# A change to a kernel

A Trainium2 kernel in raw Bass. Each change is traced through the code before it is run; then its result is given, and at the end why.

## The inputs

From the reference program:

~~~python
kernel_name = 'mk_conv_seq_d2_conv_nchw64_60dc70'
~~~

The reference program's inputs, by name, type and shape:

~~~text
x: float32 [2, 64, 512, 512]
L0_conv_conv_w: float32 [64, 64]
L0_conv_conv_b: float32 [64]
L0_conv_ln_w: float32 [64]
L0_conv_ln_b: float32 [64]
L1_conv_w1: float32 [64, 64, 20, 20]
~~~

## The kernel

This version passes the check below. Parts that the changes do not touch are left out, as marked.

~~~python
import numpy as np
import concourse.bass as bass
from concourse import mybir
from contextlib import ExitStack
N = 512
C = 64
NIMG = 2 * C
LOW = 259
MAIN = 256
REM = LOW - MAIN
TAPS = 8
CH = 4
BAND = 67
WIN = 96
RG = 16
NRG = NIMG // RG
MODES = 20
KC = 2 * MODES
UP = 66
RING = 16
PRE = 10
BIAS_ROW = 96
TINY = 1e-25
KEEP = 129
WIDE = 2 * KEEP
FREQ = MODES + 1
SB = 2 * FREQ
HALF = FREQ
OUTS = 4
SIZE = 46000
FIFTH = 80
GM = 8
def constants():
    rec_lo = np.array([0.23037781330885523, 0.7148465705525415, 0.6308807679295904, -0.02798376941698385,
                       -0.18703481171888114, 0.030841381835986965, 0.032883011666982945,
                       -0.010597401784997278], np.float32).astype(np.float64)
    lo = rec_lo
    hi = (rec_lo * np.array([-1.0, 1.0] * 4))[::-1]
# ... lines 39 to 71 left out
    dft_w = np.stack([np.cos(a * pos[:, :, None] * k), np.sin(a * pos[:, :, None] * k)], 2)
    dft_w = dft_w.transpose(1, 0, 2, 3).reshape(128, CH, KC)
    dft_h = np.zeros((128, CH, 2, MODES, WIN))
    for k2 in range(MODES):
        ang = a * pos[:, :, None] * k
        sh = a * (k + k2)
# ... lines 78 to 92 left out
def stacked(v):
    bits = v.astype(np.float32).view(np.uint32)
    high = ((bits + 0x800) & np.uint32(0xFFFFF000)).view(np.float32).astype(np.float64)
    low = v - high
    gap = np.zeros((1, v.shape[1]))
    return np.concatenate([high, low[:HALF], gap, high, low[HALF:], gap])
def gauss():
    x = np.arange(-4, 5, dtype=np.float64)
    g = np.exp(-0.5 * x * x)
    return g / g.sum()
def up_start(m):
    return [0, 64, 129, LOW - UP][m]
def build(nc, x, conv_wt, conv_b, ln_w, ln_b, w_modes, k, out):
    fp32 = mybir.dt.float32
    ALU = mybir.AluOpType
    ACT = mybir.ActivationFunctionType
    AX = mybir.AxisListType
# ... lines 110 to 112 left out
    low_dram = nc.dram_tensor("low_scratch", (NIMG, LOW + 2, LOW), fp32).ap()
    f_dram = nc.dram_tensor("f_scratch", (N, KC, NIMG), fp32).ap()
    m_dram = nc.dram_tensor("m_scratch", (MODES, MODES, 2, C), fp32).ap()
    mb_dram = nc.dram_tensor("mb_scratch", (2, MODES, MODES, 2, C), fp32).ap()
    ctx = ExitStack()
    with ctx:
        sem = lambda name: ctx.enter_context(nc.semaphore(name))
        arena_t = ctx.enter_context(nc.sbuf_tensor("arena", [128, SIZE], fp32))
        upr = ctx.enter_context(nc.sbuf_tensor("upr", [128, CH, 128], f32r))
        rh = [ctx.enter_context(nc.sbuf_tensor(f"rh{i}", [128, CH, 2, 128], f32r)) for i in range(2)]
        rl = [ctx.enter_context(nc.sbuf_tensor(f"rl{i}", [128, CH, 2, 128], f32r)) for i in range(2)]
        hsyn = ctx.enter_context(nc.sbuf_tensor("hsyn", [128, N], f32r))
        wsyn = ctx.enter_context(nc.sbuf_tensor("wsyn", [128, WIDE], f32r))
        blk = [ctx.enter_context(nc.sbuf_tensor(f"blk{i}", [128, 2, 64], f32r)) for i in range(2)]
        ust = [ctx.enter_context(nc.sbuf_tensor(f"ust{i}", [128, N], f32r)) for i in range(2)]
        psum = ctx.enter_context(nc.psum_tensor("banks", [128, 8, 512], fp32))
        top = [0]
        def carve(*shape):
            n = int(np.prod(shape))
            v = arena_t[:, top[0]:top[0] + n]
            top[0] += n + n % 2
            assert top[0] <= SIZE, top[0]
            if len(shape) == 1:
                return v
            names = "abcd"[:len(shape)]
            return v.rearrange(f"p ({' '.join(names)}) -> p {' '.join(names)}",
                               **{c: s for c, s in zip(names[1:], shape[1:])})
        def spread(ap, dims):
            return bass.AP(tensor=ap.tensor, offset=ap.offset, ap=[ap.ap[0]] + [list(d) for d in dims])
# ... lines 142 to 150 left out
        dft_w = carve(CH, KC)
# ... lines 152 to 177 left out
        tt = [carve(CH, 2, 128) for _ in range(2)]
        fs = [carve(2, 128) for _ in range(2)]
        p2_top = top[0]
        dft_h = carve(CH, 2, MODES, WIN)
        top[0] = keep_top
        ft = carve(CH, KC * 128)
# ... lines 184 to 186 left out
        xm, xn, sp, sm = (carve(MODES, MODES) for _ in range(4))
        assert top[0] <= p2_top
        top[0] = p2_top
        pair = [carve(400) for _ in range(2)]
        pmix = carve(400, 2)
        diag = [carve(10, 512) for _ in range(2)]
# ... lines 193 to 200 left out
        bb = carve(SB, NIMG)
        assert top[0] <= p2_top
        top[0] = keep_top + 2800
        hilo = carve(SB, NIMG)
# ... lines 205 to 239 left out
        upper_added = sem("upper_added")
        added = sem("added")
        y_done = sem("y_done")
        squared = sem("squared")
        summed = sem("summed")
        std_done = sem("std_done")
        rstd_done = sem("rstd_done")
        vn_done = sem("vn_done")
        vb_done = sem("vb_done")
        t_done = sem("t_done")
        f_done = sem("f_done")
        f_copied = sem("f_copied")
        f_out = [sem(f"f_out{i}") for i in range(2)]
        tail_in = sem("tail_in")
        ft_in = [sem(f"ft_in{i}") for i in range(CH)]
        spec = sem("spec")
        flip = sem("flip")
        pair_in = sem("pair_in")
        pm = sem("pm")
        w_in = [sem(f"w_in{i}") for i in range(5)]
        mode_done = sem("mode_done")
        diag_done = sem("diag_done")
        diag_out = [sem(f"diag_out{i}") for i in range(2)]
        syn_in = sem("syn_in")
        bb_zero = sem("bb_zero")
        mb_out = sem("mb_out")
        bb_in = sem("bb_in")
        split = sem("split")
        tables = sem("tables")
        ust_done = sem("ust_done")
        mk_in = sem("mk_in")
        chan = sem("chan")
        blk_done = sem("blk_done")
        u_done = sem("u_done")
        u_copied = sem("u_copied")
        o_done = sem("o_done")
        ov_done = sem("ov_done")
        oa_done = sem("oa_done")
        o_out = [sem(f"o_out{i}") for i in range(OUTS)]
        NCONST = 12
        GROUPS = N // 2
        ITER = GROUPS // 4
        MIXES = GROUPS - 4
        def on(n, end=GROUPS):
            return not isinstance(n, int) or 0 <= n < end
        bank = lambda b: psum[:, b, :]
        block = ctx.enter_context(nc.Block())
        def upper(h):
            j = ((h * 2 + 1) * LOW + N) // (2 * N)
            return j % RING, (j + 1) % RING
        def rev(t, kind):
            if kind == 0:
                return bass.AP(tensor=t.tensor, offset=t.offset + MODES - 1, ap=[t.ap[0], [-1, MODES - 1]])
            if kind == 1:
                return bass.AP(tensor=t.tensor, offset=t.offset + MODES * (MODES - 1), ap=[t.ap[0], [-MODES, MODES - 1], [1, 1]])
            return bass.AP(tensor=t.tensor, offset=t.offset + MODES * MODES - 1, ap=[t.ap[0], [-MODES, MODES - 1], [-1, MODES - 1]])
        @block.sync
        def _(sp_):
            for dst, src in ((dwt_h, k["dwt_h"]), (dwt_w, k["dwt_w"]), (up_w, k["up_w"]), (up_h, k["up_h"]),
                             (dft_w, k["dft_w"])):
                n = src.shape[1]
                sp_.dma_start(arena_t[:, dst.offset:dst.offset + n], src).then_inc(const_in, 16)
            sp_.dma_start(arena_t[0:6 * RG, dwt_rem.offset:dwt_rem.offset + 2 * RG * REM], k["dwt_rem"]).then_inc(const_in, 16)
            for half in range(2):
                sp_.dma_start(wt[64 * half:64 * half + 64, :], conv_wt).then_inc(const_in, 16)
            for dst, src in ((lnw_bc, ln_w), (lnb_bc, ln_b), (cb_bc, conv_b)):
                sp_.dma_start(dst, bass.AP(tensor=src.tensor, offset=0, ap=[[0, 128], [1, C]])).then_inc(const_in, 16)
            sp_.dma_start(acol, bass.AP(tensor=ln_w.tensor, offset=0, ap=[[1, C], [0, 2], [1, 1]])).then_inc(const_in, 16)
            for g in range(NRG):
# ... lines 309 to 312 left out
            def image(n, s, wait):
                if wait is not None:
                    sp_.wait_ge(z_done, wait)
                sp_.dma_start(xs[s], x[bass.ds(n, 1), :, :].rearrange("a (m p) w -> p (a m) w", p=128)).then_inc(x_in[s], 16)
                sp_.dma_start(out[bass.ds(n, 1), :, KEEP:N - KEEP].rearrange("a (m p) w -> p (a m) w", p=128), zero)\
                   .then_inc(zero_out, 16)
# ... lines 319 to 324 left out
                sp_.wait_ge(low_out[s], 16 * NIMG // 2)
                sp_.wait_ge(r_out[s], 3 * 16 * NRG // 2)
            sp_.wait_ge(zero_out, 16 * NIMG)
            sp_.dma_start(pre, low_dram[:, 0:PRE - 1, :]).then_inc(pre_in, 16)
            sp_.dma_start(xt[0], x[:, 0:4, :]).then_inc(xt_in[0], 16)
            sp_.dma_start(srow[0], low_dram[:, PRE - 1:PRE + 1, :]).then_inc(srow_in[0], 16)
            sp_.dma_start(xt[1], x[:, 4:8, :]).then_inc(xt_in[1], 16)
            sp_.dma_start(srow[1], low_dram[:, PRE + 1:PRE + 3, :]).then_inc(srow_in[1], 16)
            sp_.dma_start(arena_t[:, dft_h.offset:dft_h.offset + CH * 2 * MODES * WIN], k["dft_h"]).then_inc(tail_in, 16)
            def rows(i):
                for q in range(4):
                    n = i * 4 + q
                    s = q // 2
                    if on(n - 5):
                        sp_.wait_ge(f_copied, n - 4)
                        sp_.dma_start(f_dram[bass.ds(n * 2 - 10, 2), :, :].rearrange("h k c -> k h c"), fs[1 - q % 2][0:KC, :, :])\
                           .then_inc(f_out[1 - q % 2], 16)
                    if q % 2 and on(n + 4):
                        sp_.wait_ge(y_done, n + 1)
                        sp_.dma_start(xt[s], x[:, bass.ds(i * 8 + (8 + 4 * s), 4), :]).then_inc(xt_in[s], 16)
                    if q % 2 and on(n + 4, MIXES):
                        sp_.wait_ge(mixed, n + (PRE + 1))
                        sp_.dma_start(srow[s], low_dram[:, bass.ds(i * 4 + (PRE + 3 + 2 * s), 2), :]).then_inc(srow_in[s], 16)
            rows(0)
            rows(1)
            with sp_.Fori(2, ITER - 2) as i:
                rows(i)
            rows(ITER - 2)
            rows(ITER - 1)
            rows(ITER)
            rows(ITER + 1)
            for s in range(2):
                sp_.wait_ge(f_out[s], 16 * GROUPS // 2)
            for m in range(CH):
                sp_.dma_start(ft[:, m, :], f_dram[128 * m:128 * m + 128, :, :].rearrange("h k c -> h (k c)")).then_inc(ft_in[m], 16)
            sp_.wait_ge(spec, 1)
            for v in range(3):
                sp_.dma_start(w_ring[v], w_modes[:, FIFTH * v:FIFTH * v + FIFTH, :]).then_inc(w_in[v], 16)
            for dst, src in ((stage, k["syn_h"]), (stage_w, k["syn_w"])):
                sp_.dma_start(dst, src).then_inc(syn_in, 16)
            sp_.wait_ge(flip, 7)
            for s, src in ((0, sp), (1, sm)):
                for b in range(2):
                    v = src.rearrange("p a b -> p (a b)")
                    sp_.dma_start(pair[b][64 * s:64 * s + 64, :], v[b:b + 127:2, :]).then_inc(pair_in, 16)
            for v in range(5):
                sp_.wait_ge(diag_done, 10 * (v + 1))
                if v < 2:
                    sp_.dma_start(w_ring[v], w_modes[:, FIFTH * (v + 3):FIFTH * (v + 4), :]).then_inc(w_in[v + 3], 16)
                for e in range(GM):
                    dst = m_dram.rearrange("a c b o -> (a c) b o")[FIFTH * v + e:FIFTH * v + FIFTH:GM, :, :].rearrange("g b o -> b g o")
                    sp_.dma_start(dst, diag[v % 2][2 * e:2 * e + 2, :, C * e:C * e + C]).then_inc(diag_out[v % 2], 16)
            sp_.wait_ge(diag_out[0], 16 * GM * 3)
            sp_.wait_ge(diag_out[1], 16 * GM * 2)
            sp_.dma_start(mk[0:100, :, :].rearrange("p a o -> p (a o)"),
                          m_dram.rearrange("a (c r) b o -> (a c) (r b o)", r=4)).then_inc(mk_in, 16)
            sp_.wait_ge(chan, 13)
            for sign, src in enumerate((mbl[0], mneg)):
                sp_.dma_start(mb_dram[sign:sign + 1].rearrange("s a (c r) b o -> (s a c) (r b o)", r=4),
                              src[0:100, :, :].rearrange("p a o -> p (a o)")).then_inc(mb_out, 16)
            sp_.wait_ge(mb_out, 32)
            sp_.wait_ge(bb_zero, 1)
            for even, odd in ((0, HALF), (2 * HALF, 64 + HALF), (64, 64 + 2 * HALF)):
                for ga, gb, sh in ((0, 0, 0), (1, 1, 0), (1, 0, 1), (0, 1, 1)):
                    p, c = (odd if ga else even) + sh, FREQ * gb + sh
                    sp_.dma_start(bb[p:p + MODES, c:c + MODES, :],
                                  mb_dram[min(ga + gb + sh, 1)].rearrange("a c b o -> c a (b o)")).then_inc(bb_in, 16)
            def store(n, s):
                sp_.wait_ge(ov_done, n + 1)
                sp_.wait_ge(oa_done, n + 1)
                dst = out[bass.ds(n, 1), :, :].rearrange("a (m p) w -> p (a m) w", p=128)
                for e in range(2):
                    sp_.dma_start(dst[:, :, e * (N - KEEP):e * (N - KEEP) + KEEP], ot[s][:, :, KEEP * e:KEEP * e + KEEP])\
                       .then_inc(o_out[s], 16)
            with sp_.Fori(0, NIMG // OUTS) as i:
                for s in range(OUTS):
# ... lines 401 to 404 left out
        def _(pool):
            pool.memset(zero, 0.0).then_inc(zeroed, 1)
            pool.memset(wmix, 0.0).then_inc(zeroed, 1)
            for s in range(2):
                pool.memset(rh[s][:, :, :, :].bitcast(fp32), 0.0).then_inc(zeroed, 1)
                pool.memset(rl[s][:, :, :, :].bitcast(fp32), 0.0).then_inc(zeroed, 1)
            pool.memset(eps, 1e-5).then_inc(zeroed, 1)
            for g in range(NRG):
                s = g % 2
                pool.wait_ge(r_rec, g + 1)
                if g >= 2:
                    pool.wait_ge(r_out[s], 48 * (g // 2))
                pool.tensor_tensor(low[s][0:48, 0, :], num[s][0:48, 0, :], rec[s][0:48, 0, :], ALU.mult).then_inc(r_low, 1)
            def product(n, s, reuse):
                pool.wait_ge(rec_done, n + 1)
                if reuse is not None:
                    pool.wait_ge(low_out[s], reuse)
                pool.tensor_tensor(low[s], num[s], rec[s], ALU.mult).then_inc(low_done, 1)
            for s in range(2):
                pool.wait_ge(r_out[s], 24 * NRG)
            product(0, 0, None)
            product(1, 1, None)
            with pool.Fori(1, NIMG // 2) as i:
                product(i * 2, 0, i * 16)
                product(i * 2 + 1, 1, i * 16)
            def window(i):
                for q in range(4):
                    n = i * 4 + q
                    if on(n - 2):
                        v = yp[(q - 2) % 4]
                        pool.wait_ge(rstd_done, n - 1)
                        wide = v.rearrange("p t (o b) -> p t o b", b=2)
                        pool.tensor_tensor(wide, wide, spread(rstd[q % 2], [(2, 8), (0, C), (1, 2)]), ALU.mult).then_inc(vn_done, 1)
                        pool.wait_ge(vn_done, n - 1)
                        pool.tensor_tensor(v, v, spread(lnq, [(0, 8), (1, 128)]), ALU.add).then_inc(vb_done, 1)
            window(0)
            window(1)
            with pool.Fori(2, ITER - 1) as i:
                window(i)
            window(ITER - 1)
            window(ITER)
            pool.wait_ge(pair_in, 64)
            pool.memset(bb, 0.0).then_inc(bb_zero, 1)
            for s in range(2):
                pool.memset(blk[s][:, :, 3 * HALF:].bitcast(fp32), 0.0).then_inc(bb_zero, 1)
            pool.wait_ge(split, 3)
            def block_of(n, s, first=False):
                if not first:
                    pool.wait_ge(u_done, n - 1)
                one = hilo[:, :, bass.ds(n, 1)]
                src = lambda dims: bass.AP(tensor=one.tensor, offset=one.offset, ap=[one.ap[0]] + dims)
                pool.tensor_copy(blk[s][:, :, 0:SB], src([[0, 2], [NIMG, SB]])).then_inc(blk_done, 1)
                pool.tensor_copy(blk[s][:, :, SB:3 * HALF], src([[NIMG * HALF, 2], [NIMG, HALF]])).then_inc(blk_done, 1)
            block_of(0, 0, True)
            block_of(1, 1, True)
            with pool.Fori(1, NIMG // 2) as i:
                block_of(i * 2, 0)
                block_of(i * 2 + 1, 1)
        @block.scalar
        def _(act):
            for g in range(NRG + 1):
                if g < NRG:
                    s = g % 2
                    act.wait_ge(r_z, g + 1)
                    if g >= 2:
                        act.wait_ge(r_f, g - 1)
                    act.activation(zrem[s].rearrange("p m f n -> p (m f n)"), psum[:, s, 0:CH * 96], ACT.Copy).then_inc(r_zc, 1)
                if g >= 1:
                    n = g - 1
                    s = n % 2
                    act.wait_ge(r_f, n + 1)
                    if n >= 2:
                        act.wait_ge(r_nd, 2 * (n - 1))
                    act.activation(hl[s][0:48, 0, :], psum[0:48, 6 + s, 0:LOW], ACT.Copy).then_inc(r_sq, 1)
                    act.activation(sqa[s][0:48, 0, :], psum[0:48, 4 + s, 0:LOW], ACT.Square, scale=10.0).then_inc(r_sq, 1)
                    act.activation(sqb[s][0:48, 0, :], psum[0:48, 6 + s, 0:LOW], ACT.Square, scale=10.0).then_inc(r_sq, 1)
                    act.wait_ge(r_low, n + 1)
                    dst = low_dram[RG * n:RG * n + RG, :, :]
                    act.dma_start(dst[:, MAIN:LOW, :], low[s][0:48, 0, :]).then_inc(r_out[s], 16)
                    for extra in range(2):
                        act.dma_start(dst[:, LOW + extra:LOW + extra + 1, :], low[s][2:48:REM, 0:1, :]).then_inc(r_out[s], 16)
            act.wait_ge(r_nd, 2 * NRG)
            def copy_z(n, s, first=False):
                for m in range(CH):
                    act.wait_ge(z_done, n * 4 + (m + 1))
                    if not first and m == 0:
                        act.wait_ge(lhhl_done, n - 1)
                    act.activation(zs[s][:, m, :], bank(m), ACT.Copy).then_inc(z_copied, 1)
            def squares(n, s, first=False):
                act.wait_ge(lhhl_done, n + 1)
                if not first:
                    act.wait_ge(nd_done, n * 2 - 2)
                act.activation(hl[s], psum[:, 6:8, 0:LOW], ACT.Copy).then_inc(sq_done, 1)
                act.activation(sqa[s], psum[:, 4:6, 0:LOW], ACT.Square, scale=10.0).then_inc(sq_done, 1)
                act.activation(sqb[s], psum[:, 6:8, 0:LOW], ACT.Square, scale=10.0).then_inc(sq_done, 1)
            def store_low(n, s):
                act.wait_ge(low_done, n + 1)
                act.dma_start(low_dram[bass.ds(n, 1), 0:MAIN, :].rearrange("a (t p) w -> p (a t) w", p=128), low[s])\
                   .then_inc(low_out[s], 16)
# ... lines 504 to 527 left out
            def high(row, pair_n, s, half, b):
                act.wait_ge(mixed, row + 1)
                if on(pair_n - 2):
                    act.wait_ge(upped, pair_n - 1)
                act.activation(rh[s][0:UP, :, half, :], psum[0:UP, b, :].rearrange("p (m c) -> p m c", c=128), ACT.Copy)\
                    .then_inc(rhi, 1)
            def ring_pair(pair_n, reuse=None):
                act.wait_ge(upped, pair_n + 1)
                if reuse is not None:
                    act.wait_ge(added, reuse)
                both = psum[:, 5:7, :].rearrange("p k (m r c) -> p (k m) r c", r=2, c=128)
                for r in range(2):
                    slot = (pair_n * 2 + r) % RING
                    act.activation(ring[:, bass.ds(slot, 1), :].rearrange("p a (m c) -> p (a m) c", c=128), both[:, :, r, :], ACT.Copy)\
                        .then_inc(ringed, 1)
# ... lines 543 to 547 left out
            ring_pair(PRE // 2 - 1)
            def window(i):
                for q in range(4):
                    n = i * 4 + q
                    s = q % 2
                    reuse = i * 4 - 4 if on(n - 8) else None
                    if on(n - 5):
                        act.wait_ge(f_done, n - 4)
                        if on(n - 7):
                            act.wait_ge(f_out[1 - s], (i * 2 + (q - 5) // 2) * 16)
                        act.activation(fs[1 - s][0:KC, :, :].rearrange("p h c -> p (h c)"), psum[0:KC, 7, 0:256], ACT.Copy).then_inc(f_copied, 1)
                    if on(n, MIXES):
                        high(n + PRE, (PRE + 2 * (q // 2)) // 2 + i * 2, 1 - q // 2, s, 4)
                    if on(n - 2):
                        act.wait_ge(summed, n - 1)
                        if on(n - 4):
                            act.wait_ge(rstd_done, n - 3)
                        act.activation(std[s], var[s], ACT.Sqrt, bias=eps, scale=1.0 / C).then_inc(std_done, 1)
                    if on(n - 1):
                        act.wait_ge(added, n)
                        if on(n - 3):
                            act.wait_ge(summed, n - 2)
                        act.activation(sq[1 - s], yp[(q - 1) % 4], ACT.Square).then_inc(squared, 1)
                    if q == 2 and on(n, MIXES):
                        ring_pair(i * 2 + PRE // 2, reuse)
                    if q == 0 and on(n - 4, MIXES):
                        ring_pair(i * 2 + PRE // 2 - 1, reuse)
                    if on(n - 3):
                        act.wait_ge(vb_done, n - 2)
                        if on(n - 5):
                            act.wait_ge(f_done, n - 4)
                        act.activation(tt[1 - s].rearrange("p m h c -> p (m h c)"), yp[(q - 3) % 4].rearrange("p a c -> p (a c)"), ACT.Relu)\
                            .then_inc(t_done, 1)
            window(0)
            window(1)
            with act.Fori(2, ITER - 1) as i:
                window(i)
            window(ITER - 1)
            window(ITER)
            window(ITER + 1)
            for g in range(50):
                act.wait_ge(mode_done, g + 1)
                v = g // 10
                if v >= 2 and g % 10 == 0:
                    act.wait_ge(diag_out[v % 2], 16 * GM * (v // 2))
                act.activation(diag[v % 2][0:16, g % 10, :], psum[0:16, g % 4, :], ACT.Copy).then_inc(diag_done, 1)
            act.wait_ge(syn_in, 32)
            act.activation(hsyn[:, :], stage, ACT.Copy).then_inc(tables, 1)
            act.activation(wsyn[:, :], stage_w, ACT.Copy).then_inc(tables, 1)
            act.wait_ge(bb_in, 16 * 12)
            act.activation(hilo[:, SB // 2:, :].bitcast(f32r), bb[:, SB // 2:, :], ACT.Copy).then_inc(split, 1)
            def high_of(n, s):
                act.wait_ge(u_done, n + 1)
                if not (isinstance(n, int) and n < 2):
                    act.wait_ge(o_done, n * 2 - 2)
                act.activation(ust[s][:, :], psum[:, s, :], ACT.Copy).then_inc(u_copied, 1)
            def lower(n, s, round_):
                act.wait_ge(o_done, n * 2 + 2)
                if round_ is not None:
                    act.wait_ge(o_out[s], round_ * 32)
                act.activation(ot[s][:, 2:4, :], psum[:, 4:6, 0:WIDE], ACT.Copy).then_inc(oa_done, 1)
            high_of(0, 0)
            high_of(1, 1)
# ... lines 611 to 622 left out
        def _(dve):
# ... lines 624 to 653 left out
            def gate(n, s, lh, hl_v, sa, sb, nu, de, re, squares, nd, done, count, reuse):
                dve.wait_ge(squares, n * 3 + 3)
                if reuse is not None:
                    dve.wait_ge(reuse[0], reuse[1])
                dve.tensor_tensor(nu, lh, hl_v, ALU.add).then_inc(nd, 1)
                dve.scalar_tensor_tensor(de, sa, 1.0 + 1e-6, sb, ALU.add, ALU.add).then_inc(nd, 1)
                dve.wait_ge(nd, n * 2 + 2)
                dve.reciprocal(re, de).then_inc(done, 1)
# ... lines 662 to 667 left out
            def image(n, s, reuse=True):
                gate(n, s, psum[:, 4:6, 0:LOW], hl[s], sqa[s], sqb[s], num[s], den[s], rec[s],
                     sq_done, nd_done, rec_done, n, (low_done, n - 1) if reuse else None)
# ... lines 671 to 677 left out
            def low_part(row, s, half, b):
                dve.wait_ge(rhi, row + 2)
                dve.tensor_tensor(rl[s][0:UP, :, half, :], psum[0:UP, b, :].rearrange("p (m c) -> p m c", c=128),
                                  rh[s][0:UP, :, half, :].bitcast(fp32), ALU.subtract).then_inc(rlo, 1)
            for r in range(PRE):
                low_part(r, r // 2 % 2, r % 2, r % 4)
            def invert(n, s):
                if on(n - 2, GROUPS):
                    dve.wait_ge(std_done, n - 1)
                    if on(n - 4):
                        dve.wait_ge(vn_done, n - 3)
                    dve.reciprocal(rstd[s], std[s]).then_inc(rstd_done, 1)
            def add_row(q, h, hh, slot, f, base):
                o = yp[q].rearrange("p (m h) c -> p m h c", h=2)[:, :, hh, :]
                return dve.scalar_tensor_tensor(
                    o, ring[:, bass.ds(slot, 1), :].rearrange("p a (m c) -> p (a m) c", c=128),
                    up_h[:, bass.ds(h, 1), f:f + 1].rearrange("p a b -> p (a b)"), o if base is None else base[:, :, hh, :],
                    ALU.mult, ALU.add)
            def window(i):
                for q in range(4):
                    n = i * 4 + q
                    s = q % 2
                    if on(n, MIXES):
                        low_part(n + PRE, 1 - q // 2, s, 4)
                    if on(n):
                        dve.wait_ge(y_done, n + 1)
                        dve.wait_ge(ringed, i * 4 + (8, 8, 8, 10)[q])
                        if on(n - 4):
                            dve.wait_ge(t_done, n - 3)
                        y = psum[:, 2 * s:2 * s + 2, :].rearrange("p k (m h c) -> p (k m) h c", h=2, c=128)
                        for hh in range(2):
                            h = n * 2 + hh
                            add_row(q, h, hh, upper(h)[0], 0, y).then_inc(upper_added, 1)
                            if hh == 0:
                                invert(n, s)
                        for hh in range(2):
                            h = n * 2 + hh
                            dve.wait_ge(upper_added, n * 2 + 1 + hh)
                            last = add_row(q, h, hh, upper(h)[1], 1, None)
                        last.then_inc(added, 1)
                    else:
                        invert(n, s)
                    if on(n - 1):
                        dve.wait_ge(squared, n)
                        if on(n - 3):
                            dve.wait_ge(std_done, n - 2)
                        dve.tensor_reduce(var[1 - s], sq[1 - s].rearrange("p t (o b) -> p t b o", b=2), axis=AX.X, op=ALU.add)\
                           .then_inc(summed, 1)
            window(0)
            window(1)
            with dve.Fori(2, ITER - 1) as i:
                window(i)
            window(ITER - 1)
            window(ITER)
            dve.wait_ge(spec, 1)
            flat = xm.rearrange("p a b -> p (a b)")
            dve.tensor_scalar(flat, psum[:, 0, 0:400], acol, None, ALU.mult).then_inc(flip, 1)
            dve.wait_ge(flip, 1)
            dve.tensor_copy(xn[:, 0, 0:1], xm[:, 0, 0:1]).then_inc(flip, 1)
            dve.tensor_copy(xn[:, 0, 1:], rev(xm, 0)).then_inc(flip, 1)
            dve.tensor_copy(xn[:, 1:, 0:1], rev(xm, 1)).then_inc(flip, 1)
            dve.tensor_copy(xn[:, 1:, 1:], rev(xm, 2)).then_inc(flip, 1)
            dve.wait_ge(flip, 5)
            dve.tensor_tensor(sp, xm, xn, ALU.add).then_inc(flip, 1)
            dve.tensor_tensor(sm, xm, xn, ALU.subtract).then_inc(flip, 1)
            dve.wait_ge(pair_in, 64)
            for b in range(2):
                dve.tensor_scalar(pmix[:, :, b], pair[1 - b], 0.5 * (1 - near), None, ALU.mult).then_inc(pm, 1)
            dve.wait_ge(pm, 2)
            for b in range(2):
                dve.scalar_tensor_tensor(pmix[:, :, b], pair[b], 0.5 * near, pmix[:, :, b], ALU.mult, ALU.add).then_inc(pm, 1)
            dve.wait_ge(mk_in, 16)
            dve.tensor_copy(mpad[0:100, :, 4:4 + C], mk[0:100]).then_inc(chan, 1)
            dve.tensor_copy(mpad[0:100, :, 0:4], spread(mk[0:100, :, 0:1], [(C, 8), (0, 4)])).then_inc(chan, 1)
            dve.tensor_copy(mpad[0:100, :, 4 + C:8 + C], spread(mk[0:100, :, C - 1:C], [(C, 8), (0, 4)])).then_inc(chan, 1)
            dve.wait_ge(chan, 3)
            dve.tensor_scalar(mbl[0][0:100], mpad[0:100, :, 0:C], g9[0], None, ALU.mult).then_inc(chan, 1)
            for t in range(1, 9):
                dve.wait_ge(chan, 3 + t)
                dve.scalar_tensor_tensor(mbl[t % 2][0:100], mpad[0:100, :, t:t + C], g9[t], mbl[1 - t % 2][0:100], ALU.mult, ALU.add)\
                   .then_inc(chan, 1)
            dve.wait_ge(chan, 12)
            dve.tensor_scalar(mneg[0:100], mbl[0][0:100], -1.0, None, ALU.mult).then_inc(chan, 1)
            dve.wait_ge(bb_in, 16 * 12)
            dve.tensor_copy(hilo[:, 0:SB // 2, :].bitcast(f32r), bb[:, 0:SB // 2, :]).then_inc(split, 1)
            dve.wait_ge(split, 2)
            lows = slice(64, 64 + SB)
            dve.tensor_tensor(hilo[lows], bb[lows], hilo[lows], ALU.subtract).then_inc(split, 1)
            def low_of(n, s):
                dve.wait_ge(u_copied, n + 1)
                dve.tensor_tensor(ust[s][lows, :], psum[lows, s, :], ust[s][lows, :].bitcast(fp32), ALU.subtract)\
                   .then_inc(ust_done, 1)
            def upper_half(n, s, round_):
                dve.wait_ge(o_done, n * 2 + 1)
                if round_ is not None:
                    dve.wait_ge(o_out[s], round_ * 32)
                dve.tensor_copy(ot[s][:, 0:2, :], psum[:, 2:4, 0:WIDE]).then_inc(ov_done, 1)
# ... lines 775 to 788 left out
        def _(pe):
            pe.wait_ge(const_in, 16 * NCONST)
            for g in range(NRG + 1):
                if g < NRG:
# ... lines 793 to 796 left out
                    for m in range(CH):
                        last = pe.matmul(psum[:, s, 96 * m:96 * m + 96], xrem[s][0:6 * RG, 128 * m:128 * m + 128],
                                         dwt_rem[0:6 * RG, :, :].rearrange("p f n -> p (f n)"), start=True, stop=True)
                    last.then_inc(r_z, 1)
                if g >= 1:
                    n = g - 1
# ... lines 803 to 807 left out
                    for f in range(2):
                        for m in range(CH):
                            ws = min(64 * m, LOW - WIN)
                            last = pe.matmul(psum[0:48, 4 + 2 * f + s, ws:ws + WIN], zrem[s][:, m, 1 - f, :],
                                             dwt_w[:, m, f, :], start=(m == 0), stop=(m == CH - 1), skip_group_check=True)
                    last.then_inc(r_f, 1)
            pe.wait_ge(r_zc, NRG)
            pe.wait_ge(r_sq, 3 * NRG)
            pe.wait_ge(r_nd, 2 * NRG)
            def along_h(n, s, xcount, first=False):
                pe.wait_ge(x_in[s], xcount)
                for c in range(CH):
                    if not first:
                        pe.wait_ge(z_copied, n * 4 + (c - 3))
                    o = psum[:, c, :].rearrange("p (f n) -> p f n", f=2)
                    for m in range(CH):
                        w = min(BAND, MAIN - 64 * m)
                        last = pe.matmul(o[:, :, 64 * m:64 * m + w], xs[s][:, m, 128 * c:128 * c + 128],
                                         dwt_h[:, m, :, 0:w], start=(m == 0), stop=(m == CH - 1), skip_group_check=True)
                    last.then_inc(z_done, 1)
            def along_w(n, s, first=False):
# ... lines 829 to 832 left out
                for f in range(2):
                    for t in range(2):
                        for m in range(CH):
                            ws = min(64 * m, LOW - WIN)
                            at = MAIN * (1 - f) + 128 * t
                            last = pe.matmul(psum[:, 4 + 2 * f + t, ws:ws + WIN], zs[s][:, m, at:at + 128],
                                             dwt_w[:, m, f, :], start=(m == 0), stop=(m == CH - 1), skip_group_check=True)
                last.then_inc(lhhl_done, 1)
            along_h(0, 0, 16, True)
            along_h(1, 1, 16)
# ... lines 843 to 856 left out
            def mix(tile, row, b):
                for m in range(CH):
                    last = pe.matmul(psum[0:UP, b, 128 * m:128 * m + 128], tile[:, row, up_start(m):up_start(m) + UP],
                                     wmix, start=True, stop=True)
                last.then_inc(mixed, 1)
            def upsample(p, s):
                pe.wait_ge(rlo, p * 2 + 2)
                if on(p - 1):
                    pe.wait_ge(ringed, p * 2)
                for m in range(CH):
                    for t in (rh, rl):
                        last = pe.matmul(psum[:, 5 + m // 2, 256 * (m % 2):256 * (m % 2) + 256], upr[:, m, :],
                                         t[s][:, m, :, :].rearrange("p r c -> p (r c)"), start=(t is rh), stop=(t is rl))
                last.then_inc(upped, 1)
            pe.wait_ge(pre_in, 16)
            pe.wait_ge(rhi, 1)
            for p in range(PRE // 2):
                for r in (2 * p, 2 * p + 1):
                    if r >= 4:
                        pe.wait_ge(rlo, r - 3)
                    mix(pre, max(r - 1, 0), r % 4)
                if p:
                    upsample(p - 1, (p - 1) % 2)
            upsample(PRE // 2 - 1, (PRE // 2 - 1) % 2)
            def window(i):
                for q in range(4):
                    n = i * 4 + q
                    s = q % 2
                    if on(n, MIXES):
                        if q % 2 == 0:
                            pe.wait_ge(srow_in[q // 2], i * 16 + 16)
                        pe.wait_ge(rlo, n + PRE)
                        mix(srow[q // 2], q % 2, 4)
                    if q == 2 and on(n, MIXES):
                        upsample(i * 2 + PRE // 2, 1)
                    if q == 0 and on(n - 4, MIXES):
                        upsample(i * 2 + PRE // 2 - 1, 0)
                    if on(n):
                        if on(n - 2):
                            pe.wait_ge(upper_added, n * 2 - 2)
                        if q % 2 == 0:
                            pe.wait_ge(xt_in[q // 2], i * 16 + 16)
                        for m in range(CH):
                            for hh in range(2):
                                at = 256 * (m % 2) + 128 * hh
                                last = pe.matmul(psum[:, 2 * s + m // 2, at:at + 128],
                                                 xt[q // 2][:, 2 * (q % 2) + hh, 128 * m:128 * m + 128], wmix, start=True, stop=True)
                        last.then_inc(y_done, 1)
                    if on(n - 4):
                        pe.wait_ge(t_done, n - 3)
                        if on(n - 5):
                            pe.wait_ge(f_copied, n - 4)
                        for m in range(CH):
                            last = pe.matmul(psum[0:KC, 7, 0:256], dft_w[:, m, :],
                                             tt[s][:, m, :, :].rearrange("p h c -> p (h c)"), start=(m == 0), stop=(m == CH - 1))
                        last.then_inc(f_done, 1)
            window(0)
            window(1)
            with pe.Fori(2, ITER - 1) as i:
                window(i)
            window(ITER - 1)
            window(ITER)
            pe.wait_ge(tail_in, 16)
            for m in range(CH):
                pe.wait_ge(ft_in[m], 16)
                for k2 in range(MODES):
                    for cs in range(2):
                        at = (cs * MODES + k2) * 128
                        last = pe.matmul(psum[:, 0, MODES * k2:MODES * k2 + WIN], ft[:, m, at:at + 128], dft_h[:, m, cs, k2, :],
                                         start=(m == 0 and k2 == 0 and cs == 0), stop=(m == 3 and k2 == MODES - 1 and cs == 1),
                                         skip_group_check=True)
            last.then_inc(spec, 1)
            pe.wait_ge(flip, 1)
            pe.wait_ge(pm, 4)
            for g in range(50):
                v = g // 10
                if g % 10 == 0:
                    pe.wait_ge(w_in[v], 16)
                if g >= 4:
                    pe.wait_ge(diag_done, g - 3)
                at = GM * (g % 10)
                pe.matmul(psum[0:16, g % 4, :], pmix[:, GM * g:GM * g + GM, :].rearrange("p m b -> p (m b)"),
                          w_ring[v % 3][:, at:at + GM, :].rearrange("p m o -> p (m o)"), start=True, stop=True).then_inc(mode_done, 1)
            def along_h_of(n, s):
                pe.wait_ge(blk_done, n * 2 + 2)
                if not (isinstance(n, int) and n < 2):
                    pe.wait_ge(ust_done, n - 1)
                pe.matmul(psum[:, s, :], blk[s][:, :, :].rearrange("p j k -> p (j k)"), hsyn[:, :], start=True, stop=True)\
                  .then_inc(u_done, 1)
            def along_w_of(n, s):
                pe.wait_ge(ust_done, n + 1)
                for half in range(2):
                    if not (isinstance(n, int) and n < 1):
                        pe.wait_ge(oa_done if half else ov_done, n)
                    for t in range(2):
                        c = 2 * half + t
                        last = pe.matmul(psum[:, 2 + c, 0:WIDE], ust[s][:, 128 * c:128 * c + 128], wsyn[:, :], start=True, stop=True)
                    last.then_inc(o_done, 1)
            pe.wait_ge(tables, 2)
            pe.wait_ge(diag_done, 50)
            along_h_of(0, 0)
            along_h_of(1, 1)
# ... lines 959 to 965 left out
def kernel(**inputs):
# ... lines 967 to 979 left out
    handle = lambda n, a: nc.dram_tensor(n, a.shape, mybir.dt.float32, kind="ExternalInput").ap()
    aps = {n: handle(n, a) for n, a in arrays.items()}
    k = {n: handle("k_" + n, a) for n, a in consts.items()}
    out = nc.dram_tensor("out", (NIMG, N, N), mybir.dt.float32, kind="ExternalOutput").ap()
# ... lines 984 to 988 left out
~~~

## The check

Each version is built for the chip and then run in the instruction-level simulator with its race detector on. The run must end, and the outputs must be finite and agree with the reference within bounds. A version can fail by a data race, a semaphore race, a deadlock, NaN or inf, wrong values, a read of memory that it has not written, or a refusal by the build. The simulator fills memory that was never written with NaN and refuses most reads of bytes that still belong to an earlier tile.

## Change 1, to the kernel above

~~~diff
--- before.py
+++ after.py
@@ -26,6 +26,7 @@
 FREQ = MODES + 1
 SB = 2 * FREQ
 HALF = FREQ
+FIRST = 16
 OUTS = 4
 SIZE = 46000
 FIFTH = 80
@@ -251,7 +252,7 @@
         f_copied = sem("f_copied")
         f_out = [sem(f"f_out{i}") for i in range(2)]
         tail_in = sem("tail_in")
-        ft_in = [sem(f"ft_in{i}") for i in range(CH)]
+        ft_in = [[sem(f"ft_in{i}_{j}") for j in range(2)] for i in range(CH)]
         spec = sem("spec")
         flip = sem("flip")
         pair_in = sem("pair_in")
@@ -265,6 +266,7 @@
         mb_out = sem("mb_out")
         bb_in = sem("bb_in")
         split = sem("split")
+        split_v = sem("split_v")
         tables = sem("tables")
         ust_done = sem("ust_done")
         mk_in = sem("mk_in")
@@ -293,6 +295,19 @@
             if kind == 1:
                 return bass.AP(tensor=t.tensor, offset=t.offset + MODES * (MODES - 1), ap=[t.ap[0], [-MODES, MODES - 1], [1, 1]])
             return bass.AP(tensor=t.tensor, offset=t.offset + MODES * MODES - 1, ap=[t.ap[0], [-MODES, MODES - 1], [-1, MODES - 1]])
+        def load_pair(queue, s, src):
+            for b in range(2):
+                v = src.rearrange("p a b -> p (a b)")
+                queue.dma_start(pair[b][64 * s:64 * s + 64, :], v[b:b + 127:2, :]).then_inc(pair_in, 16)
+        def store_modes(queue, v, e):
+            dst = m_dram.rearrange("a c b o -> (a c) b o")[FIFTH * v + e:FIFTH * v + FIFTH:GM, :, :].rearrange("g b o -> b g o")
+            queue.dma_start(dst, diag[v % 2][2 * e:2 * e + 2, :, C * e:C * e + C]).then_inc(diag_out[v % 2], 16)
+        def load_blocks(queue, parts):
+            for even, odd in parts:
+                for ga, gb, sh in ((0, 0, 0), (1, 1, 0), (1, 0, 1), (0, 1, 1)):
+                    p, c = (odd if ga else even) + sh, FREQ * gb + sh
+                    queue.dma_start(bb[p:p + MODES, c:c + MODES, :],
+                                    mb_dram[min(ga + gb + sh, 1)].rearrange("a c b o -> c a (b o)")).then_inc(bb_in, 16)
         @block.sync
         def _(sp_):
             for dst, src in ((dwt_h, k["dwt_h"]), (dwt_w, k["dwt_w"]), (up_w, k["up_w"]), (up_h, k["up_h"]),
@@ -331,10 +346,22 @@
             sp_.dma_start(xt[1], x[:, 4:8, :]).then_inc(xt_in[1], 16)
             sp_.dma_start(srow[1], low_dram[:, PRE + 1:PRE + 3, :]).then_inc(srow_in[1], 16)
             sp_.dma_start(arena_t[:, dft_h.offset:dft_h.offset + CH * 2 * MODES * WIN], k["dft_h"]).then_inc(tail_in, 16)
-            def rows(i):
+            def load_spectrum(m):
+                for cs in range(2):
+                    at = cs * MODES * 128
+                    sp_.dma_start(ft[:, m, at:at + MODES * 128],
+                                  f_dram[128 * m:128 * m + 128, cs * MODES:cs * MODES + MODES, :].rearrange("h k c -> h (k c)"))\
+                       .then_inc(ft_in[m][cs], 16)
+            def rows(i, last_window=False):
                 for q in range(4):
                     n = i * 4 + q
                     s = q // 2
+                    if last_window and q == 0:
+                        sp_.wait_ge(y_done, GROUPS)
+                        load_spectrum(0)
+                    if last_window and q in (1, 2):
+                        sp_.wait_ge(added, GROUPS)
+                        load_spectrum(q)
                     if on(n - 5):
                         sp_.wait_ge(f_copied, n - 4)
                         sp_.dma_start(f_dram[bass.ds(n * 2 - 10, 2), :, :].rearrange("h k c -> k h c"), fs[1 - q % 2][0:KC, :, :])\
@@ -351,29 +378,25 @@
                 rows(i)
             rows(ITER - 2)
             rows(ITER - 1)
-            rows(ITER)
+            rows(ITER, True)
             rows(ITER + 1)
             for s in range(2):
                 sp_.wait_ge(f_out[s], 16 * GROUPS // 2)
-            for m in range(CH):
-                sp_.dma_start(ft[:, m, :], f_dram[128 * m:128 * m + 128, :, :].rearrange("h k c -> h (k c)")).then_inc(ft_in[m], 16)
-            sp_.wait_ge(spec, 1)
+            load_spectrum(CH - 1)
             for v in range(3):
+                sp_.wait_ge(spec, v + 1)
                 sp_.dma_start(w_ring[v], w_modes[:, FIFTH * v:FIFTH * v + FIFTH, :]).then_inc(w_in[v], 16)
+            sp_.wait_ge(spec, CH)
             for dst, src in ((stage, k["syn_h"]), (stage_w, k["syn_w"])):
                 sp_.dma_start(dst, src).then_inc(syn_in, 16)
             sp_.wait_ge(flip, 7)
-            for s, src in ((0, sp), (1, sm)):
-                for b in range(2):
-                    v = src.rearrange("p a b -> p (a b)")
-                    sp_.dma_start(pair[b][64 * s:64 * s + 64, :], v[b:b + 127:2, :]).then_inc(pair_in, 16)
+            load_pair(sp_, 0, sp)
             for v in range(5):
                 sp_.wait_ge(diag_done, 10 * (v + 1))
                 if v < 2:
                     sp_.dma_start(w_ring[v], w_modes[:, FIFTH * (v + 3):FIFTH * (v + 4), :]).then_inc(w_in[v + 3], 16)
-                for e in range(GM):
-                    dst = m_dram.rearrange("a c b o -> (a c) b o")[FIFTH * v + e:FIFTH * v + FIFTH:GM, :, :].rearrange("g b o -> b g o")
-                    sp_.dma_start(dst, diag[v % 2][2 * e:2 * e + 2, :, C * e:C * e + C]).then_inc(diag_out[v % 2], 16)
+                for e in range(GM if v < 4 else GM // 2):
+                    store_modes(sp_, v, e)
             sp_.wait_ge(diag_out[0], 16 * GM * 3)
             sp_.wait_ge(diag_out[1], 16 * GM * 2)
             sp_.dma_start(mk[0:100, :, :].rearrange("p a o -> p (a o)"),
@@ -383,12 +406,8 @@
                 sp_.dma_start(mb_dram[sign:sign + 1].rearrange("s a (c r) b o -> (s a c) (r b o)", r=4),
                               src[0:100, :, :].rearrange("p a o -> p (a o)")).then_inc(mb_out, 16)
             sp_.wait_ge(mb_out, 32)
-            sp_.wait_ge(bb_zero, 1)
-            for even, odd in ((0, HALF), (2 * HALF, 64 + HALF), (64, 64 + 2 * HALF)):
-                for ga, gb, sh in ((0, 0, 0), (1, 1, 0), (1, 0, 1), (0, 1, 1)):
-                    p, c = (odd if ga else even) + sh, FREQ * gb + sh
-                    sp_.dma_start(bb[p:p + MODES, c:c + MODES, :],
-                                  mb_dram[min(ga + gb + sh, 1)].rearrange("a c b o -> c a (b o)")).then_inc(bb_in, 16)
+            sp_.wait_ge(bb_zero, 3)
+            load_blocks(sp_, ((0, HALF), (2 * HALF, 64 + HALF)))
             def store(n, s):
                 sp_.wait_ge(ov_done, n + 1)
                 sp_.wait_ge(oa_done, n + 1)
@@ -447,7 +466,7 @@
             pool.memset(bb, 0.0).then_inc(bb_zero, 1)
             for s in range(2):
                 pool.memset(blk[s][:, :, 3 * HALF:].bitcast(fp32), 0.0).then_inc(bb_zero, 1)
-            pool.wait_ge(split, 3)
+            pool.wait_ge(split_v, 2)
             def block_of(n, s, first=False):
                 if not first:
                     pool.wait_ge(u_done, n - 1)
@@ -457,7 +476,10 @@
                 pool.tensor_copy(blk[s][:, :, SB:3 * HALF], src([[NIMG * HALF, 2], [NIMG, HALF]])).then_inc(blk_done, 1)
             block_of(0, 0, True)
             block_of(1, 1, True)
-            with pool.Fori(1, NIMG // 2) as i:
+            for n in range(2, FIRST):
+                block_of(n, n % 2)
+            pool.wait_ge(split_v, 4)
+            with pool.Fori(FIRST // 2, NIMG // 2) as i:
                 block_of(i * 2, 0)
                 block_of(i * 2 + 1, 1)
         @block.scalar
@@ -585,17 +607,26 @@
             window(ITER - 1)
             window(ITER)
             window(ITER + 1)
+            act.wait_ge(flip, 7)
+            load_pair(act, 1, sm)
             for g in range(50):
                 act.wait_ge(mode_done, g + 1)
                 v = g // 10
                 if v >= 2 and g % 10 == 0:
                     act.wait_ge(diag_out[v % 2], 16 * GM * (v // 2))
                 act.activation(diag[v % 2][0:16, g % 10, :], psum[0:16, g % 4, :], ACT.Copy).then_inc(diag_done, 1)
+            for e in range(GM // 2, GM):
+                act.wait_ge(diag_done, 50)
+                store_modes(act, 4, e)
             act.wait_ge(syn_in, 32)
             act.activation(hsyn[:, :], stage, ACT.Copy).then_inc(tables, 1)
             act.activation(wsyn[:, :], stage_w, ACT.Copy).then_inc(tables, 1)
+            act.wait_ge(mb_out, 32)
+            act.wait_ge(bb_zero, 3)
+            load_blocks(act, ((64, 64 + 2 * HALF),))
             act.wait_ge(bb_in, 16 * 12)
-            act.activation(hilo[:, SB // 2:, :].bitcast(f32r), bb[:, SB // 2:, :], ACT.Copy).then_inc(split, 1)
+            for lo, hi in ((0, FIRST), (FIRST, NIMG)):
+                act.activation(hilo[:, SB // 2:, lo:hi].bitcast(f32r), bb[:, SB // 2:, lo:hi], ACT.Copy).then_inc(split, 1)
             def high_of(n, s):
                 act.wait_ge(u_done, n + 1)
                 if not (isinstance(n, int) and n < 2):
@@ -729,7 +760,7 @@
                 window(i)
             window(ITER - 1)
             window(ITER)
-            dve.wait_ge(spec, 1)
+            dve.wait_ge(spec, CH)
             flat = xm.rearrange("p a b -> p (a b)")
             dve.tensor_scalar(flat, psum[:, 0, 0:400], acol, None, ALU.mult).then_inc(flip, 1)
             dve.wait_ge(flip, 1)
@@ -759,10 +790,12 @@
             dve.wait_ge(chan, 12)
             dve.tensor_scalar(mneg[0:100], mbl[0][0:100], -1.0, None, ALU.mult).then_inc(chan, 1)
             dve.wait_ge(bb_in, 16 * 12)
-            dve.tensor_copy(hilo[:, 0:SB // 2, :].bitcast(f32r), bb[:, 0:SB // 2, :]).then_inc(split, 1)
-            dve.wait_ge(split, 2)
             lows = slice(64, 64 + SB)
-            dve.tensor_tensor(hilo[lows], bb[lows], hilo[lows], ALU.subtract).then_inc(split, 1)
+            for t, (lo, hi) in enumerate(((0, FIRST), (FIRST, NIMG))):
+                dve.tensor_copy(hilo[:, 0:SB // 2, lo:hi].bitcast(f32r), bb[:, 0:SB // 2, lo:hi]).then_inc(split_v, 1)
+                dve.wait_ge(split, t + 1)
+                dve.wait_ge(split_v, 2 * t + 1)
+                dve.tensor_tensor(hilo[lows, :, lo:hi], bb[lows, :, lo:hi], hilo[lows, :, lo:hi], ALU.subtract).then_inc(split_v, 1)
             def low_of(n, s):
                 dve.wait_ge(u_copied, n + 1)
                 dve.tensor_tensor(ust[s][lows, :], psum[lows, s, :], ust[s][lows, :].bitcast(fp32), ALU.subtract)\
@@ -878,6 +911,14 @@
                 if p:
                     upsample(p - 1, (p - 1) % 2)
             upsample(PRE // 2 - 1, (PRE // 2 - 1) % 2)
+            def w_spectrum(n, s):
+                pe.wait_ge(t_done, n + 1)
+                if on(n - 1):
+                    pe.wait_ge(f_copied, n)
+                for m in range(CH):
+                    last = pe.matmul(psum[0:KC, 7, 0:256], dft_w[:, m, :],
+                                     tt[s][:, m, :, :].rearrange("p h c -> p (h c)"), start=(m == 0), stop=(m == CH - 1))
+                last.then_inc(f_done, 1)
             def window(i):
                 for q in range(4):
                     n = i * 4 + q
@@ -903,29 +944,30 @@
                                                  xt[q // 2][:, 2 * (q % 2) + hh, 128 * m:128 * m + 128], wmix, start=True, stop=True)
                         last.then_inc(y_done, 1)
                     if on(n - 4):
-                        pe.wait_ge(t_done, n - 3)
-                        if on(n - 5):
-                            pe.wait_ge(f_copied, n - 4)
-                        for m in range(CH):
-                            last = pe.matmul(psum[0:KC, 7, 0:256], dft_w[:, m, :],
-                                             tt[s][:, m, :, :].rearrange("p h c -> p (h c)"), start=(m == 0), stop=(m == CH - 1))
-                        last.then_inc(f_done, 1)
+                        w_spectrum(n - 4, s)
             window(0)
             window(1)
             with pe.Fori(2, ITER - 1) as i:
                 window(i)
             window(ITER - 1)
-            window(ITER)
-            pe.wait_ge(tail_in, 16)
-            for m in range(CH):
-                pe.wait_ge(ft_in[m], 16)
+            def along_h_part(m, cs):
+                pe.wait_ge(ft_in[m][cs], 16)
                 for k2 in range(MODES):
-                    for cs in range(2):
-                        at = (cs * MODES + k2) * 128
-                        last = pe.matmul(psum[:, 0, MODES * k2:MODES * k2 + WIN], ft[:, m, at:at + 128], dft_h[:, m, cs, k2, :],
-                                         start=(m == 0 and k2 == 0 and cs == 0), stop=(m == 3 and k2 == MODES - 1 and cs == 1),
-                                         skip_group_check=True)
-            last.then_inc(spec, 1)
+                    at = (cs * MODES + k2) * 128
+                    last = pe.matmul(psum[:, 0, MODES * k2:MODES * k2 + WIN], ft[:, m, at:at + 128], dft_h[:, m, cs, k2, :],
+                                     start=(m == 0 and k2 == 0 and cs == 0), stop=(m == 3 and k2 == MODES - 1 and cs == 1),
+                                     skip_group_check=True)
+                if cs:
+                    last.then_inc(spec, 1)
+            for q in range(4):
+                w_spectrum(GROUPS + q - 4, q % 2)
+                if q == 0:
+                    pe.wait_ge(tail_in, 16)
+                    pe.wait_ge(upper_added, 2 * GROUPS)
+                else:
+                    along_h_part((q - 1) // 2, (q - 1) % 2)
+            for part in range(3, 2 * CH):
+                along_h_part(part // 2, part % 2)
             pe.wait_ge(flip, 1)
             pe.wait_ge(pm, 4)
             for g in range(50):
~~~

### Trace

1. The hunks, in order.
 - `FIRST = 16`; `ft_in` becomes 4x2 semaphores; `split_v` is new.
 - Helpers `load_pair`, `store_modes` and `load_blocks` move DMA loops out of sync.
 - Sync: `load_spectrum(m)` writes `ft[:, m]` in two halves. It is called for m=0,1,2 inside `rows(ITER, True)` and for m=3 after the drain.
 - Sync: `w_ring` loads wait `spec` 1, 2, 3, and the `syn` loads wait `spec` 4. Sync keeps half of the pair, mode-store and block DMAs.
 - Pool: waits `split_v` 2, peels blocks 2..15, then waits `split_v` 4.
 - Scalar: takes the other DMA halves; its split copy goes in two column ranges.
 - Vector: waits `spec` CH; its split goes in two ranges on `split_v`.
 - PE: `w_spectrum`; the last window is replaced by an interleave with `along_h_part`.

2. Is the data in `f_dram` when `load_spectrum` reads it? GROUPS=256, ITER=64. `rows(64, True)`: n=256..259. At q=0, `y_done`>=256, then `load_spectrum(0)` reads f_dram rows 0..127, i.e. groups 0..63. The stores of those were issued by this queue long before, but same-queue order is not completion order. Some wait must show completion of the stores. Store g is issued at n=g+5 on `f_out[g%2]`. Sync itself waits no `f_out` before the drain. It waits `y_done`>=256, or `added`>=256 for q=1,2.

3. Can those waits imply it? Scalar at n waits `f_out[1 - s]` >= (i*2+(q-5)//2)*16 before overwriting `fs`. At n=255 (i=63, q=3): (3-5)//2=-1, 125*16, on `f_out[0]`: groups 0,2,...,248 stored. At n=254 (q=2): (2-5)//2=-2, 124*16 on `f_out[1]`: groups 1..247. `f_copied` for group n-5 follows that wait in scalar order. Sync's latest `f_copied` wait before q=0 of rows(64) is at n=255: `f_copied`>=251, group 250 copied, after which `f_out[0]`>=2000 and `f_out[1]`>=1984 had been seen by scalar. So groups 0..247 had landed, provided the increments on one semaphore accumulate in full. Store 250 on `f_out[0]` is issued only after `f_copied` 251, itself after the 2000 wait, so at most one store per semaphore is in flight and the count is exact.

4. Needed: m=0 groups 0..63, m=1 64..127, m=2 128..191. All are at most 247. The chain f_out -> scalar -> f_copied -> sync closes it. m=3 needs 192..255 and stays behind the full `f_out` drain of 2048 each.

5. What does `ft[m]` overwrite? `top[0] = keep_top`, `ft = carve(CH, 5120)` covers 20480 fp32 columns from keep_top, ahead of `dft_h`. The streaming buffers from keep_top to p2_top lie beneath it: their carve order is in left-out lines 152-177. `tt` and `fs` are the last before p2_top: 2*1024 + 2*256 = 2560 columns. Among the live ones at that time are `tt`, `fs`, `yp`, `sq`, `var`, `std`, `rstd`, `ring`, `dft_w`. `dft_w` is carved before them with the constants, perhaps before keep_top.

6. Sizes: SIZE 46000; `dft_h` is 4*2*20*96=15360, so p2_top <= 30640. `ft` ends at keep_top+20480; `xm`.. add 1600 and the printed assertion `top[0] <= p2_top` gives p2_top - keep_top >= 22080 plus left-out carves. `tt` and `fs` occupy the last 2560, so they start at keep_top+19520 or above; `ft[3]` covers 15360..20480, `ft[0..2]` covers 0..15360. So `tt` and `fs` are clear of m<3. m=3 waits for all `f_copied` and stores. Known pieces: `xt` two of 4*512=4096 total, `srow` two of 2*259, `ring` 16*512=8192, `yp` four of 8*128=4096, `sq` two of 1024=2048. The waits chosen (`y_done` 256 for m=0, `added` 256 for m=1,2) fit `xt` in ft[0] and `ring` in ft[1..2], with `yp` and `sq` beyond 15360. The left-out carves do not let this be fixed.

7. Is the layout consistent? Sum: `xt` 4096 + `srow` 1036 = 5132, `pre` 9*259=2331, `ring` 8192, total 15659, then `yp` 4096, `sq` 2048, `tt`+`fs` 2560: 24363. With `ft[0]` spanning 0..5120, in this order `xt`, and most of `srow`, would fall in it; then `ft[1..2]` 5120..15360 would cover `srow`'s tail, `pre` and most of ring. If so, `y_done` 256 also has all mixes behind it in PE order, since mix 251 precedes y 255. Under this order `yp` starts at 15659 > 15360. The margins agree with a design that measured them. Also at `added`>=256 the last ring read is done; `ring_pair` writes precede it through `ringed`; the left-out order leaves a residual only.

8. PE sequence. Old `window(64)` did w_spectrum for n-4=252..255 with s=q%2, and no mix; upsample at q=0 needs on(252, 252), which is false. New: `w_spectrum(GROUPS + q - 4, q % 2)` gives the same. t_done >= 253..256; f_copied >= 252..255.

9. PSUM bank 0. `along_h_part(0,0)` writes bank 0, last read by vector's `add_row` base reads of y for s=0 (banks 0,1), n=254. `upper_added`>=512 covers both hh of n=255. Closed. Bank 7 is w_spectrum's, separate. Start flag at m=0,k2=0,cs=0 clears the bank once. Later windows of 96 columns overlap and accumulate; widths reach 380+96=476<512. The `start` write sets only columns 0..95; others overwrite on first touch. The new order cs-outer gives the same additions reordered.

10. Deadlock on the interleave? Part 0 at q=1 needs ft_in[0][0], loaded at rows(64) q=0 after y_done 256: met. Part 1 at q=2 needs ft_in[0][1]. Part 2 at q=3 needs ft_in[1][0], loaded at sync q=1 of rows(64). Before it, sync q=0 waits `f_copied`>=252 (n=256), group 251, from PE `window(63)`. Sync q=1 waits `added` 256; vector reaches this with `t_done`>=252 at n=255. Free. Load 1 precedes the wait `f_copied`>=253, produced from f_done 253 = PE q=0. No cycle. `tail_in` was issued before the rows loop.

11. Spec: increments at cs=1 for each m, so 4. `w_ring[v]` waits v+1: w_ring location is in left-out lines; if it overlays ft[v], spec v+1 frees it. `dft_h[:, m]` slices are 3840 columns; a `w_ring` is FIFTH*C=5120 columns. If it starts at p2_top past pair, pmix and diag (800+800+10240), then it begins at p2_top+11840, beyond dft_h m=0..2 (11520), and m=3 data would be overwritten after spec 1. If it overlays ft[v] at keep_top + 5120v, each wait matches exactly, and 3*5120=15360 fits. p2_top+11840+15360=27200 above p2_top would need p2_top <= 18800, while p2_top >= 22080. So the ring cannot sit there; overlaying `ft` fits. `pair`, `pmix` over `dft_h` are written after flip 7, after spec 4.

12. `pair_in`: 2+2 DMAs, 64. Scalar's `flip` 7 wait covers both sp and sm. Vector and pool wait 64. `xm` is written at spec 4. Could the `bb` memset by pool after `pair_in` 64 cover `w_ring`? That memset predates this change. bb is 42*128=5376 columns and `w_ring` is read later by PE; its base is left out, unchanged in address and ordering.

13. Mode stores: v=4 splits e 0..3 on sync, 4..7 on scalar; diag_out[0] still reaches 16*8*3=384. Scalar waits diag_done 50, sync waits the same. In-flight counts: scalar's wait at v=4 is `diag_out[0]`>=256, where v=0 and v=2 stores are all that exist, since v=4 stores need diag_done 50. The `diag_out` full waits on sync cover both queues.

14. Blocks: scalar waits `mb_out` 32 and `bb_zero` 3, then 4 DMAs; sync 8; bb_in 192. Scalar reaches this after `syn_in`. Sync's `mk_in` needs scalar's v=4 stores, issued earlier. Destinations are disjoint: p 0..40, 42.., 64+21.. against 64..84 and 106... `load_blocks` odd 64+HALF=85..105, 64+42=106..126. Disjoint. All three bb_zero increments include the bb memset.

15. Split: vector copies rows 0..20 for 0..15, scalar rows 21..41. Vector waits `split` t+1, `split_v` 2t+1 (1, 3), subtract makes 2, 4. Pool waits 2 for blocks 0..15, columns 0..15 only, and 4 afterwards. Scalar order gives split 1 then 2. Pool's tensor_copy reads one column n with stride NIMG. Its 2-column disjointness from concurrent copies of 16.. is exact by element. Fori(8, 64) resumes at n=16; block_of wait u_done n-1 holds for n=2..15. `hilo` overlaps `bb`? keep_top+2800 re-top sets hilo after whatever lines; bb's location is by address unchanged: if hilo overlapped bb the old subtract would break too, since it reads bb after hilo is written.

16. Weighing: no fault is certain. The riskiest access is `load_spectrum(1)` and `(2)` over streaming buffers; `added` 256 closes `ring` and `xt`, and the sizes in steps 6 and 7 place `yp`, `sq` and `tt` outside if carved late. The `f_dram` reads close by scalar's `f_out` waits. The forecast is a pass, with the unseen carve order as the remainder.

Verdict before the run: it passes the check (chance of passing: 77 in 100).

### Result

The version passed the check.

## Why change 1 passed

A near version failed with a semaphore race:

~~~text
SemaphoreRace: PE (I-3440) waits for semaphore $151 ft_in0 >= 16, which can be met by SP (I-281) (incremented it to 16) and also by SP (I-282) (incremented it to 32): on hardware the wait may pass after either.
~~~

From that version to this one:

~~~diff
--- before.py
+++ after.py
@@ -253,5 +253,5 @@
         f_out = [sem(f"f_out{i}") for i in range(2)]
         tail_in = sem("tail_in")
-        ft_in = [sem(f"ft_in{i}") for i in range(CH)]
+        ft_in = [[sem(f"ft_in{i}_{j}") for j in range(2)] for i in range(CH)]
         spec = sem("spec")
         flip = sem("flip")
@@ -352,5 +352,5 @@
                     sp_.dma_start(ft[:, m, at:at + MODES * 128],
                                   f_dram[128 * m:128 * m + 128, cs * MODES:cs * MODES + MODES, :].rearrange("h k c -> h (k c)"))\
-                       .then_inc(ft_in[m], 16)
+                       .then_inc(ft_in[m][cs], 16)
             def rows(i, last_window=False):
                 for q in range(4):
@@ -952,5 +952,5 @@
             window(ITER - 1)
             def along_h_part(m, cs):
-                pe.wait_ge(ft_in[m], 16 * (cs + 1))
+                pe.wait_ge(ft_in[m][cs], 16)
                 for k2 in range(MODES):
                     at = (cs * MODES + k2) * 128
~~~

The place most easily broken is the split of each spectrum load. `load_spectrum(m)` now issues two DMAs back to back, and PE starts on the first half while the second may still be in flight.

In the near version both halves raised `ft_in[m]`, and PE waited `16 * (cs + 1)`. The message names that: PE (I-3440) waits `ft_in0 >= 16`, which SP (I-281, to 16) and SP (I-282, to 32) can both meet. Here `ft_in[m][cs]` gives each half its own semaphore, `.then_inc(ft_in[m][cs], 16)` and `pe.wait_ge(ft_in[m][cs], 16)`, so only one DMA can satisfy each wait. The unsplit kernel had one DMA per `ft_in[m]`.

The deciding rule is the message's. The Trainium skill's DMA page agrees: a DMA counts its engines separately, so the second DMA's early completions can fill the first one's 16, and it asks for one semaphore per in-flight slot. The near version was not run on a chip.

The early reads of `f_dram` hold too. Scalar's `f_out` waits before each reuse of `fs`, passed on through `f_copied`, show groups 0..247 landed, and `load_spectrum(2)` needs only up to 191. The m=3 load waits for both full `f_out` counts. Bank 0 is protected by `pe.wait_ge(upper_added, 2 * GROUPS)`.

The trace in hindsight. The forecast was right. Steps 3 and 4 decided the `f_dram` reads, steps 9 and 10 bank 0 and the interleave. The trace never asked why the two halves need two semaphores; step 10 uses `ft_in[0][0]` and `ft_in[0][1]` only for deadlock, so the near version's fault went untested.

Step 1 is false where it says that sync keeps half of the mode-store and block DMAs: it keeps 36 of the 40 mode stores and 8 of the 12 block DMAs, and half only of the pair DMAs. Step 7 is false: "total 15659" should be 15655, and "24363" should be 24359. Step 14 is false: "p 0..40" should be 0..41, since `odd` is 21 and `sh` 1 reaches 41; the blocks stay disjoint.

Steps 5, 6, 7, 11 and 12 rest on the left-out carve order. The pass settles, for the simulator, that the early `ft` and `w_ring` loads hit no live buffer.

To carry over. When one DMA is split into two that are in flight together and the consumer waits for each part, check that each part raises its own semaphore; a threshold of 16 on a shared one can be met by either.
